# A change to a kernel

A Trainium2 kernel in raw Bass. Each change is traced through the code before it is run; then its result is given, and at the end why.

## The inputs

The reference program's inputs, by name, type and shape:

~~~text
L0_attn_x: float32 [16, 512, 128]
L0_attn_Wq: float32 [1024, 128]
L0_attn_Wk: float32 [256, 128]
L0_attn_Wv: float32 [256, 128]
L0_attn_Wo: float32 [128, 1024]
L0_attn_qA: float32 [8, 128]
L0_attn_qB: float32 [1024, 8]
L0_attn_kA: float32 [8, 128]
L0_attn_kB: float32 [256, 8]
L0_attn_vA: float32 [8, 128]
L0_attn_vB: float32 [256, 8]
L0_attn_oA: float32 [8, 1024]
L0_attn_oB: float32 [128, 8]
L0_ffn_router_w: float32 [128, 64]
L0_ffn_router_b: float32 [64]
L0_ffn_w1: float32 [64, 128, 32]
L0_ffn_b1: float32 [64, 32]
L0_ffn_w2: float32 [64, 32, 128]
L0_ffn_b2: float32 [64, 128]
L0_ffn_sw1: float32 [2, 128, 256]
L0_ffn_sb1: float32 [2, 256]
L0_ffn_sw2: float32 [2, 256, 128]
L0_ffn_sb2: float32 [2, 128]
~~~

## The kernel

This version passes the check below. Parts that the changes do not touch are left out, as marked.

~~~python
from contextlib import ExitStack
import concourse.bass as bass
from concourse import mybir
F32 = mybir.dt.float32
F32R = mybir.dt.float32r
ALU = mybir.AluOpType
ACT = mybir.ActivationFunctionType
AX_X = mybir.AxisListType.X
P = 128
NQ, NKV, HD, RANK = 16, 4, 64, 8
HALF = HD // 2
NE, EH, TOPK = 64, 32, 8
ES, HS = 2, 256
EPS = 1e-5
LORA_SCALE = 16 / RANK
QK_SCALE = HD ** -0.5
class Batch:
    def __init__(self, const, reg=None):
        self.const, self.reg = const, reg
        self.parity = const % 2
    def plus(self, n):
        return Batch(self.const + n, self.reg)
    def index(self):
        return self.const if self.reg is None else self.reg * 2 + self.const
    def nth(self, per_batch, k):
        base = self.const * per_batch + k
        return base if self.reg is None else self.reg * (2 * per_batch) + base
    def has(self, per_batch, k):
        return self.const * per_batch + k > 0
def layer_program(nc, ctx, args, x1_dram, out):
    (x, Wq, Wk, Wv, Wo, qA, qB, kA, kB, vA, vB, oA, oB, router_w, router_b,
     w1, b1, w2, b2, sw1, sb1, sw2, sb2, cos_t, sin_t, ident_d, sel_d, sel_m_d, one_hot_d, low_rows_d, spread_d) = args
    NB, S, D = x.shape
    TT = S // P
    PAIRS = NQ // 2
    GP = PAIRS // NKV
    PERIODS = PAIRS * TT // 2
    AHEAD = 5
    ALL = NB * PERIODS
    QKV = (NQ + 2 * NKV) * HD
    OCH = QKV // P
    PROJ = TT * (QKV // 512)
    EC = NE * EH // P
    EPC = P // EH
    SC = ES * HS // P
    CHUNKS = EC + SC
    LEAD = 4
    RING = LEAD + 1
    assert D == P and S == 512 and NB % 2 == 0 and NB >= 4 and CHUNKS % RING == 0
    assert (2 * (NB - 1)) % 3 == 0 and PERIODS == 16
    def sb(name, shape, dt=F32):
        return ctx.enter_context(nc.sbuf_tensor(name, shape, dt))
    def psum(name):
        return ctx.enter_context(nc.psum_tensor(name, [P, 512], F32))
    def sem(name):
        return ctx.enter_context(nc.semaphore(name))
    def next_tensor():
        return (nc.sbuf_base + 31) // 32 * 32
# ... lines 59 to 69 left out
    wqkv_hi = sb("wqkv_hi", [P, QKV], F32R)
    wqkv_lo = sb("wqkv_lo", [P, QKV], F32R)
    at_work = next_tensor()
    xt_hi = sb("xt_hi", [P, S], F32R)
    xt_lo = sb("xt_lo", [P, S], F32R)
# ... lines 75 to 82 left out
    O_RING = PAIRS + 2
    o_t = sb("o_t", [P, O_RING, S])
    wo_hi = sb("wo_hi", [P, PAIRS, D], F32R)
    wo_lo = sb("wo_lo", [P, PAIRS, D], F32R)
    o_hi = sb("o_hi", [P, 2, S], F32R)
    o_lo = sb("o_lo", [P, 2, S], F32R)
# ... lines 89 to 108 left out
    def over(start, *tensors):
        placed = []
        for name, shape, dt in tensors:
            placed.append(nc.alloc_sbuf_tensor_at(name, shape, dt, offset=start))
            size = 4
            for n in shape[1:]:
                size *= n
            start += size
        return placed
# ... lines 118 to 178 left out
    ps_pair = [ctx.enter_context(nc.psum_tensor(f"ps_pair{i}", [P, 2, 512], F32)) for i in range(2)]
    ps_out = psum("ps_out")
    ps_prep = psum("ps_prep")
    ps_post = psum("ps_post")
# ... lines 183 to 199 left out
    max_done = sem("max_done")
    max_turned = sem("max_turned")
    max_ready = sem("max_ready")
    pv_done = sem("pv_done")
    add_done = sem("add_done")
    half_added = sem("half_added")
    sums_done = sem("sums_done")
    o_copied = sem("o_copied")
    x_loaded = sem("x_loaded")
    prep_pe = sem("prep_pe")
    prep_free = sem("prep_free")
    prep_dve = sem("prep_dve")
    prep_stat = sem("prep_stat")
    prep_rstd = sem("prep_rstd")
    prep_chain = sem("prep_chain")
    post_chain = sem("post_chain")
    xt_hi_done = sem("xt_hi_done")
    roped = sem("roped")
    rope_sum = sem("rope_sum")
    stacked_hi = sem("stacked_hi")
    stacked = sem("stacked")
    spread_done = sem("spread_done")
    y_turned = sem("y_turned")
    inv_done = sem("inv_done")
    inv_hi_done = sem("inv_hi_done")
    inv_lo_done = sem("inv_lo_done")
    scaled = sem("scaled")
    o_high = sem("o_high")
    o_low = sem("o_low")
    projected = sem("projected")
    y_copied = sem("y_copied")
    post_stat = sem("post_stat")
    post_rstd = sem("post_rstd")
    x_again_loaded = sem("x_again_loaded")
    post_dve = sem("post_dve")
    x1_done = sem("x1_done")
    x1_stored = sem("x1_stored")
    loaded_small = sem("loaded_small")
    loaded_w1 = sem("loaded_w1")
    loaded_w2 = sem("loaded_w2")
    loaded_spread = sem("loaded_spread")
    set_pe2 = sem("set_pe2")
    set_act2 = sem("set_act2")
    set_dve2 = sem("set_dve2")
    xe_loaded = sem("xe_loaded")
    norm_dve = sem("norm_dve")
    norm_stat = sem("norm_stat")
    norm_rstd = sem("norm_rstd")
    norm_chain = sem("norm_chain")
    ye_chain = sem("ye_chain")
    prep_pe2 = sem("prep_pe2")
    xe_copied = sem("xe_copied")
    split_dve = sem("split_dve")
    route_dve = sem("route_dve")
    route_exp = sem("route_exp")
    weight_ready = sem("weight_ready")
    up_done = sem("up_done")
    activated = sem("activated")
    weighted = sem("weighted")
    gated_hi_done = sem("gated_hi_done")
    gated_lo_done = sem("gated_lo_done")
# ... lines 261 to 269 left out
    def step(s):
        t = s // 2 % PERIODS
        return t // 2, 2 * (t % 2) + s % 2
    def q_of(b, pair, part):
        return q_block[(2 * b + pair // 4) % 3][:, part, pair % 4, :]
    def tile_and_columns(n):
        return (n, 2) if n < TT else ((n - TT) % TT, (n - TT) // TT)
    PROJ_AT = [r for r in range(PERIODS - 1) if r % 4 != 3]
    TURN_AT = [((r + 1, 3), (r + 2, 2), (r + 1, 3))[r % 4] for r in PROJ_AT[:-1]] + [(PERIODS, 3)]
# ... lines 279 to 281 left out
        if n + 1 < PROJ:
            first_jobs.append(("proj", n + 1))
        first_jobs.append(("turn", n))
    prep_jobs = {(4 * g - 2, 3): ("max", g, 0) for g in range(1, ALL // 4)}
    for c in range(1, NB):
        first = (c - 1) * PERIODS
        prep_jobs[first - 1, 3] = ("x", c, 0)
        for n in range(PROJ):
            prep_jobs[first + PROJ_AT[n], 1] = ("proj", c, n)
            prep_jobs[first + TURN_AT[n][0], TURN_AT[n][1]] = ("turn", c, n)
    prep_order = sorted(prep_jobs)
    assert len(prep_order) == ALL // 4 - 1 + (NB - 1) * (1 + 2 * PROJ)
    counted = [(0,) + job for job in first_jobs] + [(c, kind, n) for kind, c, n in (prep_jobs[at] for at in prep_order) if kind != "max"]
    position = {job: k for k, job in enumerate(counted)}
    def prepared(c, job):
        return position[(c,) + job] + 1
    def job_at(t, side):
        return prep_jobs.get((t, side), (None, 0, 0))
    def prep_bank(c, job):
        if c == 0 and job[0] == "proj":
            return half_bank[job[1] % 3]
        if c == 0 and job[0] == "turn":
            return (half_bank[3], ps_sum[:])[job[1] % 2]
        return ps_prep[:]
    X_STATS, X_NORM = 13, 14
    INV_HI = 1
    SPREAD = 2
    O_SPLIT = 5
    O_PROJ = 6
    Y_COPY, Y_NORMED = 14, 15
    def spread_at(r, side):
        pair = 2 * (r - SPREAD) + (side == 4)
        return pair if 0 <= pair < PAIRS else None
    def spread_bank(pair, alone):
        return half_bank[pair % 4] if alone else ps_post[:]
    def lora_of(o):
        return 0 if o < 8 else 1 if o < 10 else 2
    ROUTER_AT = {"stats": -8, "out": -6, "turn": -4, "split": -3, "logits": -2, "shift": -1, "exp": 0, "probs": 1,
                 "top": 2, "match": 3, "pick": 4, "weigh": 5, "low": 6, "turn_weights": 9, "copy": 10}
    ROUTER_FIRST = {"stats": 0, "out": 2, "turn": 4, "split": 5, "logits": 5, "shift": 6, "exp": 7, "probs": 8,
                    "top": 9, "match": 10, "pick": 11, "weigh": 12, "low": 13, "turn_weights": 14, "copy": 14}
    Y_TURN, Y_STATS, Y_NORM, Y_SUM = 2, 7, 9, 11
    ROUTE_PE = 3
    ROUTE = 11
    A_BIAS, A_BIAS_SPLIT, A_W1_SPLIT, A_SPREAD_COPY, A_W2_SPLIT = 1, 2, 3, 8, 9
    A_STATS, A_NORM, A_TURN, A_LOGITS, A_SHIFT, A_PICK, A_TURN_W = 10, 11, 12, 12, 13, 14, 15
    PIECES = CHUNKS * P // 512
    SET_DVE = 4 + 4 * PIECES
    x_tiles = x.rearrange("b (t p) d -> p (b t) d", p=P)
    x1_tiles = x1_dram.rearrange("b (t p) d -> p (b t) d", p=P)
    out_tiles = out.rearrange("b (t p) d -> p (b t) d", p=P)
    block = ctx.enter_context(nc.Block())
    def slots(slot):
        for n in range(NB):
            slot(Batch(n), left=NB - 1 - n, first=n == 0)
    def routed(b, c, stage):
        at = ROUTER_AT[stage]
        if b.const == 0 and c == ROUTER_FIRST[stage]:
            return Batch(1)
        if at < 0 and c == at + CHUNKS and b.const + 2 < NB:
            return b.plus(2)
        if at >= 0 and c == at and b.const > 0 and b.const + 1 < NB:
            return b.plus(1)
        return None
    @block.sync
    def _(sp):
# ... lines 348 to 366 left out
        def load_x(c):
            sp.wait_ge(prep_dve, c.nth(1, 0))
            sp.dma_start(x_in[:], x_tiles[:, bass.ds(c.index() * TT, TT), :]).then_inc(x_loaded, 16)
        def store_x1(a):
            sp.wait_ge(x1_done, a.nth(1, 1))
            sp.dma_start(x1_tiles[:, bass.ds(a.index() * TT, TT), :], x1).then_inc(x1_stored, 16)
        def load_x_again(a):
            if a.has(1, 0):
                sp.wait_ge(x1_done, a.nth(1, 0))
            sp.dma_start(x_again[:], x_tiles[:, bass.ds(a.index() * TT, TT), :]).then_inc(x_again_loaded, 16)
        def load_x1(c):
            sp.wait_ge(norm_dve, c.nth(1, 0))
            sp.dma_start(x_in[:], x1_tiles[:, bass.ds(c.index() * TT, TT), :]).then_inc(xe_loaded, 16)
        def load_again(a):
            if a.has(1, 0):
                sp.wait_ge(out_done, a.nth(1, 0))
            sp.dma_start(xe_again[:], x1_tiles[:, bass.ds(a.index() * TT, TT), :]).then_inc(xe_again_loaded, 16)
        def store(a):
            sp.wait_ge(out_done, a.nth(1, 1))
            sp.dma_start(out_tiles[:, bass.ds(a.index() * TT, TT), :], out_sb[:]).then_inc(out_stored, 16)
        def load_experts():
            sp.wait_ge(stacked, PROJ * NB)
            sp.dma_start(w1_sb[:, 0:EC * P].rearrange("d (e h) -> d e h", e=NE), w1.rearrange("e d h -> d e h")).then_inc(loaded_w1, 16)
            sp.dma_start(w1_sb[:, EC * P:CHUNKS * P].rearrange("d (e h) -> d e h", e=ES), sw1.rearrange("e d h -> d e h")).then_inc(loaded_w1, 16)
            sp.dma_start(w2_sb[:, 0:EC * D].rearrange("p (c d) -> p c d", d=D), w2.rearrange("(c e) h d -> (e h) c d", e=EPC)).then_inc(loaded_w2, 16)
            sp.dma_start(w2_sb[:, EC * D:CHUNKS * D].rearrange("p (c d) -> p c d", d=D), sw2.rearrange("e (c h) d -> h (e c) d", h=P)).then_inc(loaded_w2, 16)
        def load_spread():
            sp.wait_ge(pv_done, ALL - PERIODS)
            sp.dma_start(spread_raw[:], spread_d).then_inc(loaded_spread, 16)
        def load_first_x1():
            sp.wait_ge(x1_stored, 16)
            sp.wait_ge(set_dve2, 4 + 2 * PIECES)
            sp.dma_start(x_in[:], x1_tiles[:, 0:TT, :]).then_inc(xe_loaded, 16)
        def slot(b, left=0, first=False):
            if left >= 2:
                load_x(b.plus(2))
            if not left:
                load_experts()
                load_spread()
                load_first_x1()
            if not first:
                load_x_again(b.plus(-1))
                store_x1(b.plus(-1))
        def experts_slot(b, left=0, first=False):
            if left >= 2:
                load_x1(b.plus(2))
            if not first:
                load_again(b.plus(-1))
                store(b.plus(-1))
# ... lines 416 to 428 left out
    def _(pool):
# ... lines 430 to 432 left out
        def rstd_of(which, b, stat, done, chain, chain_value):
            pool.wait_ge(stat, b.nth(1, 1))
            nc.gpsimd.tensor_tensor(rstd[:, which, :], mean_var[:, which, :, 1], eps[:], ALU.add).then_inc(chain, 1)
            pool.wait_ge(chain, chain_value)
            nc.gpsimd.tensor_tensor(rstd[:, which, :], rstd[:, which, :], minus_half[:], ALU.pow).then_inc(done, 1)
# ... lines 438 to 450 left out
        def add_probs(t):
# ... lines 452 to 457 left out
            if t % 2 == 0:
                nc.gpsimd.tensor_tensor(total, probs[:, at, :, :], probs[:, at + 1, :, :], ALU.add).then_inc(add_done, 1)
            else:
                pool.wait_ge(exp_done, 2 * t + 1)
                pool.wait_ge(add_done, t)
                nc.gpsimd.tensor_tensor(total, total, probs[:, at, :, :], ALU.add).then_inc(half_added, 1)
                pool.wait_ge(exp_done, 2 * t + 2)
                pool.wait_ge(half_added, t // 2 + 1)
                nc.gpsimd.tensor_tensor(total, total, probs[:, at + 1, :, :], ALU.add).then_inc(add_done, 1)
        def out_low(a, pair):
            n = a * PAIRS + pair
            pool.wait_ge(o_high, n + 1)
            if n >= 2:
                pool.wait_ge(projected, n - 1)
            nc.gpsimd.tensor_tensor(o_lo[:, n % 2, :], o_t[:, n % O_RING, :], o_hi[:, n % 2, :].bitcast(F32),
                                    ALU.subtract).then_inc(o_low, 1)
        def gate_lo(b, c):
            pool.wait_ge(gated_hi_done, b.nth(CHUNKS, c + 1))
            if b.has(CHUNKS, c + 1 - RING):
                pool.wait_ge(down_done, b.nth(CHUNKS, c + 1 - RING))
            nc.gpsimd.tensor_tensor(gated_lo[:, c % RING, :], gated[:, c % RING, :], gated_hi[:, c % RING, :].bitcast(F32),
                                    ALU.subtract).then_inc(gated_lo_done, 1)
        def slot(b):
            for r in range(PERIODS):
# ... lines 482 to 492 left out
                if kind == "proj":
                    rotate(c, n)
        def experts_slot(b, left=0, first=False):
            for c in range(CHUNKS):
                if c + LEAD < CHUNKS:
                    gate_lo(b, c + LEAD)
                elif left:
                    gate_lo(b.plus(1), c + LEAD - CHUNKS)
                n = routed(b, c, "stats")
                if n:
                    rstd_of(2, n, norm_stat, norm_rstd, norm_chain, n.const + 1)
                if not first and c == Y_STATS:
                    rstd_of(3, b.plus(-1), post_stat2, post_rstd2, ye_chain, b.const)
# ... lines 506 to 512 left out
        for pair in range(PAIRS):
# ... lines 514 to 520 left out
    def _(act):
        def x_hi(c):
            act.wait_ge(prep_pe, prepared(c, ("x", 0)))
            nc.scalar.activation(xt_hi[:], ps_prep[:], ACT.Copy).then_inc(xt_hi_done, 1)
        def stack_hi(c, n):
            tt, col = tile_and_columns(n)
            cols = slice(tt * P, tt * P + P)
            act.wait_ge(prep_pe, prepared(c, ("turn", n)))
            bank = prep_bank(c, ("turn", n))
            if col < 2:
# ... lines 531 to 536 left out
            if c >= 2 and tt == 0:
                act.wait_ge(st_done, 2 * (c - 1) * PERIODS)
            nc.scalar.activation(k_pair[c % 2][:, :, 0, cols], bank.rearrange("p (h t) -> p h t", h=NKV), ACT.Copy).then_inc(stacked_hi, 1)
        def exp(s):
            act.wait_ge(st_done, s + 1)
            t = s // 2
            if s % 2 == 0 and t >= 2:
                act.wait_ge(pv_done, t - 1)
                act.wait_ge(add_done, t - 1)
            nc.scalar.activation(probs[:, s % 4, :, :], ps_pair[s % 2][:], ACT.Exp).then_inc(exp_done, 1)
        def copy_max(g):
            act.wait_ge(max_turned, g + 1)
            nc.scalar.activation(max_rows[:, g % 2, :], ps_prep[:], ACT.Copy).then_inc(max_ready, 1)
        def copy_out(n):
            act.wait_ge(pv_done, 2 * n + 2)
            if n >= O_RING:
                act.wait_ge(o_low, n + 1 - O_RING)
            nc.scalar.activation(o_t[:, n % O_RING, :], ps_out[:], ACT.Copy).then_inc(o_copied, 1)
        def inverse_hi(a):
            act.wait_ge(inv_done, a + 1)
            nc.scalar.activation(inv_hi[:], inv_sum[:], ACT.Copy).then_inc(inv_hi_done, 1)
        def out_hi(a, pair):
            n = a * PAIRS + pair
            act.wait_ge(scaled, n + 1)
            if n >= 2:
                act.wait_ge(projected, n - 1)
            nc.scalar.activation(o_hi[:, n % 2, :], o_t[:, n % O_RING, :], ACT.Copy).then_inc(o_high, 1)
        def copy_y(a):
            act.wait_ge(projected, (a + 1) * PAIRS)
            if a > 0:
                act.wait_ge(x1_stored, 16 * a)
            nc.scalar.activation(y_t[:], ps_post[:], ACT.Copy).then_inc(y_copied, 1)
        def copy_xe(c):
            act.wait_ge(prep_pe2, c.nth(ROUTE_PE, 1))
            if c.has(2, 0):
                act.wait_ge(split_dve, c.nth(2, 0))
            nc.scalar.activation(xe_t[:], ps_prep[:], ACT.Copy).then_inc(xe_copied, 1)
        def activate(b, c):
            act.wait_ge(up_done, b.nth(CHUNKS, c + 1))
            if c < EC:
                if b.has(EC, max(c + 1 - RING, 0)):
                    act.wait_ge(weighted, b.nth(EC, max(c + 1 - RING, 0)))
                dst = hidden
            else:
                act.wait_ge(gated_lo_done, b.nth(CHUNKS, c + 1 - RING))
                dst = gated
            nc.scalar.activation(dst[:, c % RING, :], ps_hidden[c % 2], ACT.Silu, bias=bias_cols[:, c:c + 1]).then_inc(activated, 1)
        def gate_hi(b, c):
            if c < EC:
                act.wait_ge(weighted, b.nth(EC, c + 1))
            else:
                act.wait_ge(activated, b.nth(CHUNKS, c + 1))
            if b.has(CHUNKS, c + 1 - RING):
                act.wait_ge(down_done, b.nth(CHUNKS, c + 1 - RING))
            nc.scalar.activation(gated_hi[:, c % RING, :], gated[:, c % RING, :], ACT.Copy).then_inc(gated_hi_done, 1)
        def exponentials(c):
            act.wait_ge(route_dve, c.nth(ROUTE, 3))
            nc.scalar.activation(expo[:], logits[:], ACT.Exp).then_inc(route_exp, 1)
        def copy_ye(b):
            act.wait_ge(down_done, b.nth(CHUNKS, CHUNKS))
            if b.has(1, 0):
                act.wait_ge(post_pe2, b.nth(1, 0))
            nc.scalar.activation(ye_t[:], ps_y[b.parity][:], ACT.Identity, bias=sb2_sum[:, 0:1]).then_inc(ye_copied, 1)
        def slot(b):
            last = b == NB - 1
            for r in range(PERIODS):
# ... lines 603 to 628 left out
                if t % 2 == 0 and t > 0:
                    copy_out(t // 2 - 1)
        def experts_slot(b, left=0, first=False):
            for c in range(CHUNKS):
                if c + LEAD < CHUNKS:
# ... lines 634 to 670 left out
        for n in range(PROJ):
            if n == 1:
                act.wait_ge(set_pe, 5)
                nc.scalar.activation(wo_fold[:, 0, :], ps_out[:], ACT.Copy)
                nc.scalar.activation(wo_fold[:, 1, :], ps_post[:], ACT.Copy).then_inc(set_act, 1)
            stack_hi(0, n)
        copy_max(0)
# ... lines 678 to 682 left out
        for pair in range(PAIRS):
# ... lines 684 to 694 left out
    def _(dve):
        def variance(which, src, stat):
            for t in range(TT):
                nc.vector.bn_stats(stats[:, which, t, :], src[:, t, :])
            dve.drain()
            for t in range(TT):
                last = nc.vector.bn_aggr(mean_var[:, which, t, :], stats[:, which, t, :])
            last.then_inc(stat, 1)
        def normalise(which, out, src, t):
            return nc.vector.tensor_scalar(out[:, t, :], src[:, t, :], mean_var[:, which, t, 0:1], rstd[:, which, t:t + 1],
                                           ALU.subtract, ALU.mult)
        def norm_x(c):
            dve.wait_ge(x_loaded, c.nth(16, 16))
            variance(0, x_in, prep_stat)
        def norm_x_out(c):
            dve.wait_ge(prep_rstd, c + 1)
            if c > 0:
                dve.wait_ge(prep_pe, prepared(c - 1, ("x", 0)))
            for t in range(TT):
                last = normalise(0, x_norm, x_in, t)
            last.then_inc(prep_dve, 1)
        def x_lo(c):
            dve.wait_ge(xt_hi_done, c + 1)
            nc.vector.tensor_tensor(xt_lo[:], ps_prep[:], xt_hi[:].bitcast(F32), ALU.subtract).then_inc(prep_free, 1)
        def rope_products(c, n):
            (tt, col), r = tile_and_columns(n), n % 2
            dve.wait_ge(prep_pe, prepared(c, ("proj", n)))
            width = 512 if col < 2 else NKV * HD
            bank = prep_bank(c, ("proj", n))
            src = bank[:, 0:width].rearrange("p (h i) -> p h i", i=HALF)
            cs = cos_sb[:, tt, :].unsqueeze(1).to_broadcast([P, width // HALF, HALF])
            sn = sin_sb[:, tt, :].unsqueeze(1).to_broadcast([P, width // HALF, HALF])
            nc.vector.tensor_tensor(rope_c[r][:, 0:width].rearrange("p (h i) -> p h i", i=HALF), src, cs, ALU.mult)
            if col == 2:
                if c >= 2:
                    dve.wait_ge(pv_done, (c - 1) * PERIODS)
                nc.vector.tensor_copy(v_sb[c % 2][:, tt, :], bank[:, width:512])
            dst = rope_s[r][:, 0:512] if col < 2 else rope_c[r][:, width:512]
            nc.vector.tensor_tensor(dst.rearrange("p (h i) -> p h i", i=HALF), src, sn,
                                    ALU.mult).then_inc(roped, 1)
        def stack_lo(c, n):
            tt, col = tile_and_columns(n)
            cols = slice(tt * P, tt * P + P)
            bank = prep_bank(c, ("turn", n))
            dve.wait_ge(stacked_hi, c * PROJ + n + 1)
            if col < 2:
                q = q_block[(2 * c + col) % 3]
                nc.vector.tensor_tensor(q[:, 1, :, cols], bank.rearrange("p (h t) -> p h t", h=4), q[:, 0, :, cols].bitcast(F32),
                                        ALU.subtract).then_inc(stacked, 1)
                return
            heads = k_pair[c % 2][:, :, :, cols]
            nc.vector.tensor_tensor(heads[:, :, 1, :], bank.rearrange("p (h t) -> p h t", h=NKV), heads[:, :, 0, :].bitcast(F32),
                                    ALU.subtract).then_inc(stacked, 1)
        def maxima(u):
            c, i = u // 2, u % 2
            group, pair, qt = c // 4, c % PERIODS // 2, 2 * (c % 2) + i
            dve.wait_ge(s_done, u + 1)
            if c % 4 == 0 and i == 0 and group >= 2:
                dve.wait_ge(max_turned, group - 1)
            nc.vector.reduce_max(neg_max[:, group % 2, qt, pair % GP:P:HD], ps_pair[i][:], AX_X, negate=True).then_inc(max_done, 1)
        def inverse(a):
            dve.wait_ge(sums_done, (a + 1) * PAIRS)
            nc.vector.reciprocal(inv_sum[:], ps_sum[:, 0:S // 2]).then_inc(inv_done, 1)
        def inverse_lo(a):
            dve.wait_ge(inv_hi_done, a + 1)
            nc.vector.scalar_tensor_tensor(inv_split[:], inv_hi[:].bitcast(F32), low_rows[:, 0:1], inv_sum[:],
                                           ALU.mult, ALU.add).then_inc(inv_lo_done, 1)
        def scale_out(a, pair, alone=False):
            n = a * PAIRS + pair
            dve.wait_ge(spread_done, n + 1)
            dve.wait_ge(o_copied, n + 1)
            nc.vector.tensor_tensor(o_t[:, n % O_RING, :], o_t[:, n % O_RING, :], spread_bank(pair, alone), ALU.mult).then_inc(scaled, 1)
        def y_stats(a):
            dve.wait_ge(y_turned, a + 1)
            variance(1, ps_post[:].rearrange("p (t d) -> p t d", t=TT), post_stat)
        def y_norm(a):
            dve.wait_ge(post_rstd, a + 1)
            for t in range(TT):
                last = normalise(1, x1, ps_post[:].rearrange("p (t d) -> p t d", t=TT), t)
            last.then_inc(post_dve, 1)
        def residual(a):
            dve.wait_ge(post_dve, a + 1)
            dve.wait_ge(x_again_loaded, 16 * (a + 1))
            nc.vector.tensor_tensor(x1, x1, x_again[:], ALU.add).then_inc(x1_done, 1)
        def norm_xe(c):
            dve.wait_ge(xe_loaded, c.nth(16, 16))
            variance(2, x_in, norm_stat)
        def norm_xe_out(c):
            dve.wait_ge(norm_rstd, c.nth(1, 1))
            if c.has(ROUTE_PE, 1 - ROUTE_PE):
                dve.wait_ge(prep_pe2, c.nth(ROUTE_PE, 1 - ROUTE_PE))
            for t in range(TT):
                last = normalise(2, x_norm, x_in, t)
            last.then_inc(norm_dve, 1)
        def split_x(c):
            dve.wait_ge(xe_copied, c.nth(1, 1))
            if c.has(CHUNKS, -CHUNKS):
                dve.wait_ge(up_done, c.nth(CHUNKS, -CHUNKS))
            nc.vector.tensor_copy(xe_hi[c.parity][:], xe_t[:]).then_inc(split_dve, 1)
            dve.wait_ge(split_dve, c.nth(2, 1))
            nc.vector.tensor_tensor(xe_lo[c.parity][:], xe_t[:], xe_hi[c.parity][:].bitcast(F32), ALU.subtract).then_inc(split_dve, 1)
        def per_token(k):
            return small[:, k, :].unsqueeze(2).to_broadcast([P, TT, NE])
        def shift_logits(c):
            dve.wait_ge(prep_pe2, c.nth(ROUTE_PE, 2))
            bias = router_bias[:].unsqueeze(1).to_broadcast([P, TT, NE])
            nc.vector.tensor_tensor(logits[:], ps_prep[:, 0:TT * NE].rearrange("p (t e) -> p t e", t=TT), bias, ALU.add).then_inc(route_dve, 1)
            dve.wait_ge(route_dve, c.nth(ROUTE, 1))
            nc.vector.reduce_max(small[:, 0, :], logits[:], AX_X, negate=True).then_inc(route_dve, 1)
            dve.wait_ge(route_dve, c.nth(ROUTE, 2))
            nc.vector.tensor_tensor(logits[:], logits[:], per_token(0), ALU.add).then_inc(route_dve, 1)
        def probabilities(c):
            dve.wait_ge(route_exp, c.nth(1, 1))
            nc.vector.reduce_sum(small[:, 1, :], expo[:], AX_X).then_inc(route_dve, 1)
            dve.wait_ge(route_dve, c.nth(ROUTE, 4))
            nc.vector.reciprocal(small[:, 2, :], small[:, 1, :]).then_inc(route_dve, 1)
            dve.wait_ge(route_dve, c.nth(ROUTE, 5))
            nc.vector.tensor_tensor(expo[:], expo[:], per_token(2), ALU.mult).then_inc(route_dve, 1)
        def top(c):
            dve.drain()
            for t in range(TT):
                last = nc.vector.max(top8[:, t, :], expo[:, t, :])
            last.then_inc(route_dve, 1)
        def match(c):
            dve.wait_ge(route_dve, c.nth(ROUTE, 7))
            nc.vector.reduce_sum(small[:, 3, :], top8[:], AX_X)
            for t in range(TT):
                last = nc.vector.match_replace(chosen[:, t, :], top8[:, t, :], expo[:, t, :], -1.0)
            last.then_inc(route_dve, 1)
        def pick(c):
            dve.wait_ge(route_dve, c.nth(ROUTE, 8))
            nc.vector.scalar_tensor_tensor(weights[:], chosen[:], 0.0, expo[:], ALU.is_lt, ALU.mult)
            nc.vector.reciprocal(small[:, 4, :], small[:, 3, :]).then_inc(route_dve, 1)
        def weigh(c):
            dve.wait_ge(route_dve, c.nth(ROUTE, 9))
            nc.vector.tensor_tensor(weights[:], weights[:], per_token(4), ALU.mult).then_inc(route_dve, 1)
            dve.wait_ge(route_dve, c.nth(ROUTE, 10))
            if c.has(ROUTE_PE, 0):
                dve.wait_ge(prep_pe2, c.nth(ROUTE_PE, 0))
            nc.vector.tensor_copy(weight_split[:, :, 0, :].bitcast(F32R), weights[:]).then_inc(weight_ready, 1)
        def weigh_lo(c):
            dve.wait_ge(weight_ready, c.nth(2, 1))
            nc.vector.tensor_tensor(weight_split[:, :, 1, :], weights[:], weight_split[:, :, 0, :], ALU.subtract).then_inc(weight_ready, 1)
        def copy_weights(c):
            dve.wait_ge(prep_pe2, c.nth(ROUTE_PE, 3))
            if c.has(CHUNKS, -CHUNKS):
                dve.wait_ge(down_done, c.nth(CHUNKS, -CHUNKS))
            nc.vector.tensor_copy(weight_t[c.parity][:], ps_prep[:]).then_inc(route_dve, 1)
        def weigh_hidden(b, c):
            dve.wait_ge(activated, b.nth(CHUNKS, c + 1))
            if b.has(CHUNKS, c + 1 - RING):
                dve.wait_ge(gated_lo_done, b.nth(CHUNKS, c + 1 - RING))
            nc.vector.tensor_tensor(gated[:, c % RING, :], hidden[:, c % RING, :], ps_weight[c % 3], ALU.mult).then_inc(weighted, 1)
        def ye_stats(a):
            dve.wait_ge(post_pe2, a.nth(1, 1))
            variance(3, ps_y[a.parity][:].rearrange("p (t d) -> p t d", t=TT), post_stat2)
        def ye_norm(a):
            dve.wait_ge(post_rstd2, a.nth(1, 1))
            if a.has(16, 0):
                dve.wait_ge(out_stored, a.nth(16, 0))
            for t in range(TT):
                last = normalise(3, out_sb, ps_y[a.parity][:].rearrange("p (t d) -> p t d", t=TT), t)
            last.then_inc(post_dve2, 1)
        def ye_sum(a):
            dve.wait_ge(post_dve2, a.nth(1, 1))
            dve.wait_ge(xe_again_loaded, a.nth(16, 16))
            nc.vector.tensor_tensor(out_sb[:], out_sb[:], xe_again[:], ALU.add).then_inc(out_done, 1)
        ROUTER = [("stats", norm_xe), ("out", norm_xe_out), ("split", split_x), ("shift", shift_logits), ("probs", probabilities),
                  ("top", top), ("match", match), ("pick", pick), ("weigh", weigh), ("low", weigh_lo), ("copy", copy_weights)]
        def split_weights(raw, hi, lo, loaded, piece, done_before):
            if piece == 0:
                dve.wait_ge(loaded, 32)
            cols = slice(512 * piece, 512 * piece + 512)
            nc.vector.tensor_copy(hi[:, cols], raw[:, cols]).then_inc(set_dve2, 1)
            dve.wait_ge(set_dve2, done_before + 2 * piece + 1)
            nc.vector.tensor_tensor(lo[:, cols], raw[:, cols], hi[:, cols].bitcast(F32), ALU.subtract).then_inc(set_dve2, 1)
        def ahead(r):
            if r == A_BIAS_SPLIT:
                dve.wait_ge(loaded_small, 7 * 16)
                dve.wait_ge(set_act2, 1)
                nc.vector.tensor_tensor(sb2_sum[:], bias_cols[:, CHUNKS:CHUNKS + 1], bias_cols[:, CHUNKS + 1:CHUNKS + 2], ALU.add).then_inc(set_dve2, 1)
                nc.vector.tensor_copy(b2_hi[:], b2_sb[:]).then_inc(set_dve2, 1)
                dve.wait_ge(set_dve2, 2)
                nc.vector.tensor_tensor(b2_lo[:], b2_sb[:], b2_hi[:].bitcast(F32), ALU.subtract).then_inc(set_dve2, 1)
            if A_W1_SPLIT <= r < A_W1_SPLIT + PIECES:
                split_weights(w1_sb, w1_hi, w1_lo, loaded_w1, r - A_W1_SPLIT, 3)
            if r == A_SPREAD_COPY:
                dve.wait_ge(loaded_spread, 16)
                dve.wait_ge(st_done, 2 * (ALL - PERIODS // 2))
                nc.vector.tensor_copy(spread[:], spread_raw[:]).then_inc(set_dve2, 1)
            if A_W2_SPLIT <= r < A_W2_SPLIT + PIECES:
                split_weights(w2_sb, w2_hi, w2_lo, loaded_w2, r - A_W2_SPLIT, 4 + 2 * PIECES)
            if r == A_STATS:
                norm_xe(Batch(0))
            if r == A_NORM:
                norm_xe_out(Batch(0))
            if r == A_TURN:
                split_x(Batch(0))
            if r == A_SHIFT:
                probabilities(Batch(0))
            if r == A_PICK:
                top(Batch(0))
                match(Batch(0))
                pick(Batch(0))
                weigh(Batch(0))
                weigh_lo(Batch(0))
            if r == A_TURN_W:
                copy_weights(Batch(0))
        def slot(b):
            last = b == NB - 1
            for r in range(PERIODS):
                t = b * PERIODS + r
                if b > 0 and spread_at(r - 1, 4) is not None:
                    scale_out(b - 1, spread_at(r - 1, 4))
                kind, c, n = job_at(t - 1, 3)
                if kind == "turn":
                    stack_lo(c, n)
                if kind == "x" and t > 0:
                    x_lo(c)
                if r == Y_NORMED and b > 0:
                    y_stats(b - 1)
                if last and r == A_SHIFT:
                    shift_logits(Batch(0))
                if b > 0 and spread_at(r, 1) is not None:
                    scale_out(b - 1, spread_at(r, 1))
                kind, c, n = job_at(t, 1)
                if kind == "proj":
                    rope_products(c, n)
                if t + AHEAD < ALL:
                    maxima(2 * (t + AHEAD))
                    maxima(2 * (t + AHEAD) + 1)
                kind, c, n = job_at(t, 2)
                if kind == "turn":
                    stack_lo(c, n)
                if b > 0 and r == 0:
                    inverse(b - 1)
                if b > 0 and r == INV_HI:
                    inverse_lo(b - 1)
                if r == X_STATS and b + 2 < NB:
                    norm_x(Batch(b + 2))
                if r == X_NORM and b + 2 < NB:
                    norm_x_out(b + 2)
                if r == Y_NORMED and b > 0:
                    y_norm(b - 1)
                    residual(b - 1)
                if last:
                    ahead(r)
        def experts_slot(b, left=0, first=False):
            for c in range(CHUNKS):
                if c + LEAD < EC:
                    weigh_hidden(b, c + LEAD)
                elif left and c + LEAD >= CHUNKS:
                    weigh_hidden(b.plus(1), c + LEAD - CHUNKS)
                for name, stage in ROUTER:
                    n = routed(b, c, name)
                    if n:
                        stage(n)
                if not first and c == Y_STATS:
                    ye_stats(b.plus(-1))
                if not first and c == Y_NORM:
                    ye_norm(b.plus(-1))
                if not first and c == Y_SUM:
# ... lines 957 to 964 left out
        for n in range(3):
            cols = slice(512 * n, 512 * n + 512)
            dve.wait_ge(set_act, 2 + n)
            nc.vector.tensor_copy(wqkv_hi[:, cols], w_fold[:, n, :]).then_inc(set_dve, 1)
            dve.wait_ge(set_dve, 2 + 2 * n)
            nc.vector.tensor_tensor(wqkv_lo[:, cols], w_fold[:, n, :], wqkv_hi[:, cols].bitcast(F32), ALU.subtract).then_inc(set_dve, 1)
        norm_x(Batch(1))
        for n in range(PROJ + 2):
# ... lines 973 to 976 left out
        dve.wait_ge(set_act, 5)
        nc.vector.tensor_copy(wo_hi[:].rearrange("p (a c) d -> p a (c d)", a=2), wo_fold).then_inc(set_dve, 1)
        dve.wait_ge(set_dve, 8)
        nc.vector.tensor_tensor(wo_lo[:].rearrange("p (a c) d -> p a (c d)", a=2), wo_fold,
                                wo_hi[:].rearrange("p (a c) d -> p a (c d)", a=2).bitcast(F32), ALU.subtract).then_inc(set_dve, 1)
        norm_x_out(1)
        for u in range(2 * AHEAD):
# ... lines 984 to 989 left out
        for pair in range(PAIRS):
# ... lines 991 to 1001 left out
    def _(pe):
        mm, turn = nc.tensor.matmul, nc.tensor.transpose
        def turn_x(c):
            pe.wait_ge(prep_dve, c + 1)
            for t in range(TT):
                last = turn(ps_prep[:, t * P:(t + 1) * P], x_norm[:, t, :], ident[:])
            last.then_inc(prep_pe, 1)
        def wait_first_free(job):
            kind, n = job
            if kind == "proj" and n == 0:
                pe.wait_ge(prep_free, 1)
            if kind == "proj" and n >= 3:
                pe.wait_ge(roped, n - 2)
            if kind == "turn" and n >= 2:
                pe.wait_ge(stacked, n - 1)
        def wait_prep_free(t, side):
            k = prep_order.index((t, side))
            if k == 0:
                pe.wait_ge(stacked, PROJ)
                return
            wait_prep_read(prep_jobs[prep_order[k - 1]])
        def wait_prep_read(job):
            kind, c, n = job
            if kind == "x":
                pe.wait_ge(prep_free, c + 1)
            if kind == "max":
                pe.wait_ge(max_ready, c + 1)
            if kind == "proj":
                pe.wait_ge(roped, c * PROJ + n + 1)
            if kind == "turn":
                pe.wait_ge(stacked, c * PROJ + n + 1)
        def do_job(c, job):
# ... lines 1034 to 1038 left out
            if job[0] == "proj":
                rows, cols = slice(tt * P, tt * P + P), slice(col * 512, col * 512 + 512)
                mm(bank, xt_hi[:, rows], wqkv_hi[:, cols], start=True, stop=False)
                mm(bank, xt_hi[:, rows], wqkv_lo[:, cols], start=False, stop=False)
                mm(bank, xt_lo[:, rows], wqkv_hi[:, cols], start=False, stop=True).then_inc(prep_pe, 1)
            else:
                pe.wait_ge(rope_sum, c * PROJ + n + 1)
                src = (rope_c if col < 2 else rope_s)[n % 2]
                for h in range(4):
                    last = turn(bank[:, h * P:(h + 1) * P], src[:, h * P:(h + 1) * P], ident[:])
                last.then_inc(prep_pe, 1)
        def scores(u, ahead=True):
            c, i = u // 2, u % 2
            b, pair, qt = c // PERIODS, c % PERIODS // 2, 2 * (c % 2) + i
            if pair % (PAIRS // 2) == 0:
                pe.wait_ge(stacked, b * PROJ + TT + (TT if pair else 0) + qt + 1)
            if ahead:
                pe.wait_ge(exp_done, u - 2 * AHEAD + 1)
            elif c > 0:
                pe.wait_ge(max_done, u - 1)
            q, k = q_of(b, pair, 0), k_pair[b % 2]
            for j in range(2):
                rows = slice(j * HD, j * HD + HD)
                last = mm(ps_pair[i][:, j, :], q[rows, qt * P:(qt + 1) * P], k[rows, pair // GP, 0, :], start=True, stop=True)
            last.then_inc(s_done, 1)
        def turn_max(g):
            pe.wait_ge(max_done, 8 * (g + 1))
            for qt in range(TT):
                last = turn(ps_prep[:, qt * P:(qt + 1) * P], neg_max[:, g % 2, qt, :], ident[:])
            last.then_inc(max_turned, 1)
# ... lines 1069 to 1089 left out
        def attend(t):
            b = t // PERIODS
            pe.wait_ge(exp_done, 2 * t + 2)
            if t % 2 == 0 and t > 0:
                pe.wait_ge(o_copied, t // 2)
            for s in (2 * t, 2 * t + 1):
                pair, kt = step(s)
                for j in range(2):
                    kv = pair // GP
                    last = mm(ps_out[HD * j:HD * j + HD, :], v_sb[b % 2][:, kt, kv * HD:(kv + 1) * HD], probs[:, s % 4, j, :],
                              start=(kt == 0), stop=(kt == TT - 1))
            last.then_inc(pv_done, 1)
        def row_sums(n):
            b, pair = n // PAIRS, n % PAIRS
            pe.wait_ge(add_done, 2 * n + 2)
            if pair == 0 and b > 0:
                pe.wait_ge(inv_done, b)
            for j in range(2):
                for half in range(2):
                    g = 32 * (2 * j + half)
                    last = mm(ps_sum[g:g + 32, 0:S // 2], one_hot[:, pair, :], probs_sum[:, n % 2, j, half * (S // 2):(half + 1) * (S // 2)],
                              start=(pair == 0), stop=(pair == PAIRS - 1))
            last.then_inc(sums_done, 1)
        def spread_inverse(a, pair, alone=False):
            if pair == 0:
                pe.wait_ge(inv_lo_done, a + 1)
                if not alone and a > 0:
                    pe.wait_ge(post_dve, a)
            elif not alone:
                pe.wait_ge(scaled, a * PAIRS + pair)
            elif pair >= 4:
                pe.wait_ge(scaled, a * PAIRS + pair - 3)
            bank = spread_bank(pair, alone)
            for half in range(2):
                last = mm(bank[:, half * (S // 2):(half + 1) * (S // 2)], sel[:, pair, half, :], inv_split[:], start=True, stop=True)
            last.then_inc(spread_done, 1)
        def project(a, pair, alone=False):
            n = a * PAIRS + pair
            if pair == 0 and not alone:
                pe.wait_ge(scaled, a * PAIRS + PAIRS)
            if pair == 0 and alone:
                pe.wait_ge(post_dve, a)
            pe.wait_ge(o_low, n + 1)
            mm(ps_post[:], wo_hi[:, pair, :], o_hi[:, n % 2, :], start=(pair == 0), stop=False)
            mm(ps_post[:], wo_lo[:, pair, :], o_hi[:, n % 2, :], start=False, stop=False)
            mm(ps_post[:], wo_hi[:, pair, :], o_lo[:, n % 2, :], start=False, stop=(pair == PAIRS - 1)).then_inc(projected, 1)
        def turn_y(a):
            pe.wait_ge(y_copied, a + 1)
            for t in range(TT):
                last = turn(ps_post[:, t * P:(t + 1) * P], y_t[:, t * P:(t + 1) * P], ident[:])
            last.then_inc(y_turned, 1)
        def turn_xe(c):
            pe.wait_ge(norm_dve, c.nth(1, 1))
            if c.has(ROUTE, 0):
                pe.wait_ge(route_dve, c.nth(ROUTE, 0))
            for t in range(TT):
                last = turn(ps_prep[:, t * P:(t + 1) * P], x_norm[:, t, :], ident[:])
            last.then_inc(prep_pe2, 1)
        def make_logits(c):
            pe.wait_ge(xe_copied, c.nth(1, 1))
            for t in range(TT):
                last = mm(ps_prep[:, t * NE:(t + 1) * NE], xe_t[:, t * P:(t + 1) * P], router_sb[:], start=True, stop=True)
            last.then_inc(prep_pe2, 1)
        def turn_weights(c):
            pe.wait_ge(weight_ready, c.nth(2, 2))
            for t in range(TT):
                last = turn(ps_prep[:, t * P:(t + 1) * P], weight_split[:, t, :, :].rearrange("p a e -> p (a e)"), ident[:])
            last.then_inc(prep_pe2, 1)
        def up(b, c):
            if c == 0:
                pe.wait_ge(split_dve, b.nth(2, 2))
                pe.wait_ge(route_dve, b.nth(ROUTE, ROUTE))
            if b.has(CHUNKS, c - 1):
                pe.wait_ge(activated, b.nth(CHUNKS, c - 1))
            if c < EC:
                if b.has(EC, max(c - 2, 0)):
                    pe.wait_ge(weighted, b.nth(EC, max(c - 2, 0)))
# ... lines 1167 to 1170 left out
            mm(out, w1_hi[:, cols], xe_lo[b.parity][:], start=False, stop=False)
            mm(out, w1_lo[:, cols], xe_hi[b.parity][:], start=False, stop=True).then_inc(up_done, 1)
        def down(b, c):
            out = ps_y[b.parity][:]
# ... lines 1175 to 1184 left out
            pe.wait_ge(gated_lo_done, b.nth(CHUNKS, c + 1))
            mm(out, w2_hi[:, c * D:(c + 1) * D], gated_lo[:, c % RING, :], start=False, stop=(c == CHUNKS - 1)).then_inc(down_done, 1)
        def turn_ye(a):
            pe.wait_ge(ye_copied, a.nth(1, 1))
            for t in range(TT):
                last = turn(ps_y[a.parity][:, t * P:(t + 1) * P], ye_t[:, t * P:(t + 1) * P], ident[:])
            last.then_inc(post_pe2, 1)
        def prepare(t, side):
            kind, c, n = job_at(t, side)
            if kind is None:
                return
            wait_prep_free(t, side)
            if kind == "max":
                turn_max(c)
            else:
                do_job(c, (kind, n))
        def ahead(r, side):
            if side == 1 and r == A_BIAS:
                pe.wait_ge(loaded_small, 7 * 16)
                pe.wait_ge(stacked, PROJ * NB)
                turn(ps_prep[:, 0:CHUNKS + ES], bias_rows[:], ident[0:CHUNKS + ES, 0:CHUNKS + ES]).then_inc(set_pe2, 1)
            if side == 1 and r == A_BIAS + 1:
                pe.wait_ge(set_act2, 1)
            if side == 1 and r == A_TURN:
                pe.wait_ge(max_ready, 4 * NB)
                turn_xe(Batch(0))
            if side == 2 and r == A_LOGITS:
                make_logits(Batch(0))
            if side == 1 and r == A_TURN_W:
                turn_weights(Batch(0))
        def slot(b):
            for r in range(PERIODS):
                t = b * PERIODS + r
                scores_t(2 * t)
                scores_t(2 * t + 1)
                if b > 0 and spread_at(r, 1) is not None:
                    spread_inverse(b - 1, spread_at(r, 1))
                if b == NB - 1:
                    ahead(r, 1)
                prepare(t, 1)
                if b > 0 and O_PROJ <= r < O_PROJ + PAIRS:
                    project(b - 1, r - O_PROJ)
                if t + AHEAD < ALL:
                    scores(2 * (t + AHEAD))
                    scores(2 * (t + AHEAD) + 1)
                prepare(t, 2)
                if t > 0:
                    attend(t - 1)
                if t % 2 == 0 and t > 0:
                    row_sums(t // 2 - 1)
                prepare(t, 3)
                if b > 0 and r == Y_COPY:
                    turn_y(b - 1)
                if b > 0 and spread_at(r, 4) is not None:
                    spread_inverse(b - 1, spread_at(r, 4))
                if b == NB - 1:
                    ahead(r, 2)
        def experts_slot(b, left=0, first=False):
            for c in range(CHUNKS):
                down(b, c)
                if c + LEAD < CHUNKS:
                    up(b, c + LEAD)
                elif left:
                    up(b.plus(1), c + LEAD - CHUNKS)
                n = routed(b, c, "turn")
                if n:
                    turn_xe(n)
                n = routed(b, c, "logits")
                if n:
                    make_logits(n)
                n = routed(b, c, "turn_weights")
                if n:
                    turn_weights(n)
                if not first and c == Y_TURN:
                    turn_ye(b.plus(-1))
        pe.wait_ge(ident_loaded, 16)
# ... lines 1261 to 1296 left out
        for pair in range(PAIRS + 3):
# ... lines 1298 to 1308 left out
def layer_kernel(nc, x, Wq, Wk, Wv, Wo, qA, qB, kA, kB, vA, vB, oA, oB, router_w, router_b,
                 w1, b1, w2, b2, sw1, sb1, sw2, sb2, cos_t, sin_t, ident_d, sel_d, sel_m_d, one_hot_d, low_rows_d, spread_d, out):
    x1_dram = nc.dram_tensor("x_after_attention", x.shape, F32, kind="Internal").ap()
    with ExitStack() as ctx:
        layer_program(nc, ctx, (x, Wq, Wk, Wv, Wo, qA, qB, kA, kB, vA, vB, oA, oB, router_w, router_b,
                                w1, b1, w2, b2, sw1, sb1, sw2, sb2, cos_t, sin_t, ident_d, sel_d, sel_m_d, one_hot_d, low_rows_d,
                                spread_d), x1_dram, out)
_INS = ['L0_attn_x', 'L0_attn_Wq', 'L0_attn_Wk', 'L0_attn_Wv', 'L0_attn_Wo', 'L0_attn_qA', 'L0_attn_qB', 'L0_attn_kA',
# ... lines 1317 to 1322 left out
    def tiled(a):
        return np.ascontiguousarray(a.astype(np.float32).reshape(seq // P, P, HALF).transpose(1, 0, 2))
    pairs, row = NQ // 2, np.arange(P)
# ... lines 1326 to 1341 left out
def kernel(**inputs):
# ... lines 1343 to 1350 left out
    args = [nc.dram_tensor(name, a.shape, _mybir.dt.from_np(a.dtype), kind="ExternalInput").ap()
            for name, a in arrays.items()]
    args.append(nc.dram_tensor("out_0_dram", shape, _mybir.dt.float32, kind="ExternalOutput").ap())
# ... lines 1354 to 1357 left out
~~~

## The check

Each version is built for the chip and then run in the instruction-level simulator with its race detector on. The run must end, and the outputs must be finite and agree with the reference within bounds. A version can fail by a data race, a semaphore race, a deadlock, NaN or inf, wrong values, a read of memory that it has not written, or a refusal by the build. The simulator fills memory that was never written with NaN and refuses most reads of bytes that still belong to an earlier tile.

## Change 1, to the kernel above

~~~diff
--- before.py
+++ after.py
@@ -1133,6 +1133,28 @@
             mm(ps_post[:], wo_hi[:, pair, :], o_hi[:, n % 2, :], start=(pair == 0), stop=False)
             mm(ps_post[:], wo_lo[:, pair, :], o_hi[:, n % 2, :], start=False, stop=False)
             mm(ps_post[:], wo_hi[:, pair, :], o_lo[:, n % 2, :], start=False, stop=(pair == PAIRS - 1)).then_inc(projected, 1)
+        def project_both(t, a, pair):
+            kind, c, n = job_at(t, 1)
+            at = a * PAIRS + pair
+            (tt, col), bank = tile_and_columns(n), prep_bank(c, (kind, n))
+            tokens, cols = slice(tt * P, tt * P + P), slice(col * 512, col * 512 + 512)
+            top, bottom = slice(0, HD), slice(HD, P)
+            wait_prep_free(t, 1)
+            if pair == 0:
+                pe.wait_ge(scaled, at + PAIRS)
+            pe.wait_ge(o_low, at + 1)
+            inward = [(xt_hi, wqkv_hi), (xt_hi, wqkv_lo), (xt_lo, wqkv_hi)]
+            outward = [(wo_hi, o_hi), (wo_lo, o_hi), (wo_hi, o_lo)]
+            for turn_no, (rows_in, rows_out) in enumerate(((top, bottom), (bottom, top))):
+                for term in range(3):
+                    xt, w = inward[term]
+                    wo, o = outward[term]
+                    first, end = turn_no == 0 and term == 0, turn_no == 1 and term == 2
+                    last_in = mm(bank, xt[rows_in, tokens], w[rows_in, cols], start=first, stop=end)
+                    last_out = mm(ps_post[:], wo[rows_out, pair, :], o[rows_out, at % 2, :], start=first and pair == 0,
+                                  stop=end and pair == PAIRS - 1)
+            last_in.then_inc(prep_pe, 1)
+            last_out.then_inc(projected, 1)
         def turn_y(a):
             pe.wait_ge(y_copied, a + 1)
             for t in range(TT):
@@ -1221,9 +1243,13 @@
                     spread_inverse(b - 1, spread_at(r, 1))
                 if b == NB - 1:
                     ahead(r, 1)
-                prepare(t, 1)
-                if b > 0 and O_PROJ <= r < O_PROJ + PAIRS:
-                    project(b - 1, r - O_PROJ)
+                outward = b > 0 and O_PROJ <= r < O_PROJ + PAIRS
+                if outward and job_at(t, 1)[0] == "proj":
+                    project_both(t, b - 1, r - O_PROJ)
+                else:
+                    prepare(t, 1)
+                    if outward:
+                        project(b - 1, r - O_PROJ)
                 if t + AHEAD < ALL:
                     scores(2 * (t + AHEAD))
                     scores(2 * (t + AHEAD) + 1)
~~~

### Trace

1. The diff has two hunks.
 - Hunk 1 adds `project_both(t, a, pair)` on TensorE. It reads `xt_hi`/`xt_lo`, `wqkv_hi`/`wqkv_lo`, `wo_hi`/`wo_lo` and `o_hi`/`o_lo`. It writes `ps_prep` (through `prep_bank`) and `ps_post`, waits on the prep read semaphore, `scaled` and `o_low`, and increments `prep_pe` and `projected`.
 - Hunk 2, in `slot(b)` of TensorE, calls it when `6 <= r < 14`, `b > 0` and `job_at(t, 1)` is a "proj". All other periods keep `prepare(t, 1)` and `project`.

2. When does it run? `PROJ_AT` is 0, 1, 2, 4, 5, 6, 8, 9, 10, 12, 13, 14, which are 12 entries, and `PROJ = 4 * 3 = 12`. Inside 6..13 the hits are r = 6, 8, 9, 10, 12, 13, giving n = 5, 6, 7, 8, 9, 10 and pair = 0, 2, 3, 4, 6, 7. At r = 7 and 11 there is no side-1 proj, so `project` runs with pairs 1 and 5. For b = NB-1 no side-1 "proj" exists and every pair takes `project`. For b = 0 `outward` is false. Every pair is projected once and every job done once, so both counters keep their totals.

3. Which batch is prepared? `first = (c - 1) * PERIODS`, so in slot b the job has c = b+1, which is at least 2 here. `prep_bank` therefore returns `ps_prep[:]`. The two outputs are separate banks, `ps_prep` and `ps_post`, each [128, 512] fp32, which is one 2 KiB bank.

4. Are the sums complete? Trip 0 takes contraction rows 0-63 for the inward product and 64-127 for the outward one; trip 1 swaps them. Each product gets hi·hi, hi·lo and lo·hi on both halves. That is the old K=128 sum regrouped. `first` is true once, so the inward group has one `start=True`, at turn 0 term 0. The outward one has it only at pair 0, which is r = 6. The second half never restarts either bank. Values close if the writes land one after another.

5. Are operands legal? Each pair of operands starts at the same partition, 0 or 64, with K = 64, M = 128 and N = 512. `wo[rows_out, pair, :]` is [64, 128] and `o[rows_out, at % 2, :]` is [64, 512]. Start partitions 0 and 64 are valid row tile positions. `scores` already issues K=64 products of F32R tensors. No refusal is visible.

6. Are waits kept? The old path waited through `wait_prep_free(t, 1)`, and the new one calls it too. For r = 6 the old `project` waited `scaled >= a*PAIRS + PAIRS`; the new wait is `at + PAIRS` with pair 0, the same number. `o_low >= at + 1` equals the old `n + 1`. `do_job` is partly left out, so a further wait in it cannot be compared. `xt_hi` and `xt_lo` were already ordered for this c by `prep_free`, met when n = 0 followed the "x" job.

7. Can the new wait order hang? The inward product now waits for `o_low` too. At r = 6 it needs all eight `scaled`. The last spread is side 4 of r = 5, and DVE runs its `scale_out` at the top of r = 6, before `rope_products` there. So DVE does not need the inward result first. `out_low` for pair p needs `projected >= n - 1`, which is pair p-2, issued at TensorE's period p+4, before period p+6. Where ACT and Pool call `out_hi` and `out_low` is left out; `O_SPLIT = 5` against `O_PROJ = 6` suggests one period earlier for `out_hi`. No cycle appears in the printed lines.

8. Does one increment cover all writes? `last_in` is on rows 64-127, while the turn-0 inward products ran on rows 0-63. The Trainium skill's TensorE page states that matmuls start and complete in program order, across row tiles too, so an increment on the last one is sound. `scores` relies on the same fact with its two row halves and one `s_done`. The consumers `rope_products` and `copy_y` are covered by this.

9. Do two row tiles write one bank without a wait? The issue order around the swap is:
 - I2: inward, rows 0-63, into `ps_prep`
 - O2: outward, rows 64-127, into `ps_post`
 - I3: inward, rows 64-127, into `ps_prep`
 - O3: outward, rows 0-63, into `ps_post`

 I2 and I3 hit the same bank and all four quadrants from disjoint row tiles. O2 and O3 do the same in `ps_post`. Nothing but queue order stands between either pair.

10. Does queue order suffice? The Trainium skill's PSUM page says that different row tiles may not access one bank at the same time, that software must synchronise them, and that such writes into one bank × quadrant raise a collision or give wrong sums. The defence is the interleave. I3 shares rows with O2 and so must follow it on those rows. O2 was issued after I2, and O3 follows I3. That keeps the streaming phases apart. It does not prove that I2's drain has ended: I2 and O2 start a few ns apart, and I3 may stream as soon as O2's last column has entered, while about 128 cycles of drain remain. I2's last `ps_prep` writes and I3's first ones are then nearly adjacent. Step 8's completion order says I2 finishes before I3 finishes, not before I3 begins to write.

11. How does the earlier code treat this? In `scores` the row halves j = 0 and 1 go to `ps_pair[i][:, j, :]`, two banks. `attend` and `row_sums` use column tiles of one bank, which is permitted. The printed `do_job` and `project` products use all 128 rows, so consecutive writes to their bank share rows. The new function is the first visible place where disjoint row tiles write one bank with no wait between. At r = 6 this happens at the swap in both banks, and it repeats in every `project_both`.

12. Other neighbours: a full-height product or transpose after `project_both` overlaps both row tiles and is ordered by them. The preceding `scores_t` is left out; its target is presumably a pair bank. Reads of `o_hi`/`o_lo` slot `at % 2` are released by `projected`, placed on the last outward product, and completion order covers the earlier reads. No buffer grows and no memory is newly unwritten.

13. Weighing. Arithmetic, counts, shapes and waits close. The riskiest access is I3 into `ps_prep` after I2, and its twin O3 after O2, with no semaphore between different row tiles. Queue order with the interleave may be accepted as sufficient, which would mean a pass. The stated rule asks for software synchronisation, and a detector that checks bank conflicts between row tiles would report it at the first `project_both`, b = 1, r = 6. The forecast leans to that bank conflict, with a pass as the near alternative and a hang through the left-out call sites well behind.

Verdict before the run: it fails with a data race (chance of passing: 42 in 100).

### Result

The version failed with a data race.

~~~text
PsumBankConflict: PSUM bank conflict (core 0): PE WRITE(ps_prep) and the earlier PE WRITE(ps_prep) both use PSUM bank 5, partitions 0-31, and nothing orders them: the earlier instruction is PE instruction #909 and engine PE is only synchronized with PE instructions through #888. PSUM collision: two Tensor Engine matmuls from different row tiles (stationary operands at SBUF partitions 0 and 64, tiling mode 64x128) write the same PSUM bank quadrant (partitions 0-127 and 0-127) without ordering. The PE array runs different row tiles of one tiling mode concurrently; on trn2 this is NRT error 1004 (PSUM_COLLISION) at 4 or more fp32 columns per matmul and silently wrong sums at 1-2 columns.
Prior Instruction I-15058 :  PE Matmult out=[dt.float32@ps_prep_set:[[512, 128], [1, 512]]] in=[dt.float32r@wqkv_hi_set:[[1536, 64], [1, 512]], dt.float32r@xt_lo_set+128:[[512, 64], [1, 128]]] start_tensor_calc=False stop_tensor_calc=False tile_size=(64, 128) tile_position=(0, 0) 
Current Instruction I-15060 :  PE Matmult out=[dt.float32@ps_prep_set:[[512, 128], [1, 512]]] in=[dt.float32r@wqkv_hi_set+98304:[[1536, 64], [1, 512]], dt.float32r@xt_hi_set+32896:[[512, 64], [1, 128]]] start_tensor_calc=False stop_tensor_calc=False tile_size=(64, 128) tile_position=(64, 0) 
~~~

## Trying a fix

Steps 9 and 10 found this: I-15058 is the final turn-0 inward product (`xt_lo`, row tile 0), I-15060 the first turn-1 one (row tile 64), both in `ps_prep`. A completion wait must separate the turns. Successive calls meet likewise in `ps_post`, so `projected` is awaited there.

~~~diff
--- before.py
+++ after.py
@@ -228,4 +228,5 @@
     o_low = sem("o_low")
     projected = sem("projected")
+    first_rows_done = sem("first_rows_done")
     y_copied = sem("y_copied")
     post_stat = sem("post_stat")
@@ -1143,8 +1144,13 @@
             if pair == 0:
                 pe.wait_ge(scaled, at + PAIRS)
+            else:
+                pe.wait_ge(projected, at)
+            packed = [k for k, r in enumerate(PROJ_AT) if O_PROJ <= r < O_PROJ + PAIRS]
             pe.wait_ge(o_low, at + 1)
             inward = [(xt_hi, wqkv_hi), (xt_hi, wqkv_lo), (xt_lo, wqkv_hi)]
             outward = [(wo_hi, o_hi), (wo_lo, o_hi), (wo_hi, o_lo)]
             for turn_no, (rows_in, rows_out) in enumerate(((top, bottom), (bottom, top))):
+                if turn_no == 1:
+                    pe.wait_ge(first_rows_done, a * len(packed) + packed.index(n) + 1)
                 for term in range(3):
                     xt, w = inward[term]
@@ -1154,4 +1160,6 @@
                     last_out = mm(ps_post[:], wo[rows_out, pair, :], o[rows_out, at % 2, :], start=first and pair == 0,
                                   stop=end and pair == PAIRS - 1)
+                if turn_no == 0:
+                    last_out.then_inc(first_rows_done, 1)
             last_in.then_inc(prep_pe, 1)
             last_out.then_inc(projected, 1)
~~~

The increment on the final turn-0 outward product covers all six turn-0 products, so both banks are quiet before the row tiles swap. `packed` is 5 to 10, six calls per batch, giving counts 1 to 6, then 7 onward. Both new waits count increments that TensorE issued earlier, so they add no cycle. Remaining risks are the left-out call sites and how a full-height `project` is judged after a half-height product. Chance of passing: 84 in 100.

The patched version passed the check.

The run confirms that completion waits between the row tiles satisfy the check; the patched version was not run on a chip. The patch cures the fault: `first_rows_done` waits before either bank's row tiles swap, and the paired products stay. It gives up overlap across the swap. The `projected` wait was not tested alone. It is redundant at r = 10, where the prep wait reaches a later transpose. At r = 9 the printed prep wait reaches only the last inward product, but `scores` follows the call at r = 8 and writes the pair banks, which `maxima` must read before they are reused. If `scores_t`, which is left out, waits for that read, its wait already covers the last outward product, so the run does not show that `projected` was needed.

## Why change 1 failed

The rule is in the Trainium skill's PSUM page: different row tiles may not write one bank at the same time, and software must order them. Before the change, the printed products of `do_job` and `project` used all 128 rows, and the one printed transpose on fewer rows, that of `bias_rows` in `ahead`, starts at partition 0, so no two disjoint row tiles are seen to meet there. A chip is exposed too: that page measured error 1004 for such writes at 4 or more columns, and these have 512. This exact interleave was not run on one.

The trace in hindsight. The forecast was right. Steps 9 and 10 decided it, naming the bank, the swap and the missing wait. Step 12's "is ordered by them" (full-height products after the call) has no stated source. The check passed the full-height `project` at r = 7, which gains no `projected` wait after the call at r = 6, but this does not test the claim: waits in the left-out `scores_t` may already order the two.

The added `projected` wait makes explicit the order at a boundary that step 12 did not list, whether or not `scores_t` orders it already: at r = 8 the last outward product uses rows 0-63, and at r = 9 the first one uses rows 64-127, both into `ps_post`.

Step 10's picture of drain against streaming is a guess; the failing run settles only that the checker rejects queue order between row tiles. Step 7 rested on left-out call sites for `out_hi` and `out_low`. The failing run stopped at the bank conflict and left the hang question open; the patched version, with the same `o_low` wait, ran to the end. Steps 6 and 12 also rested partly on left-out lines of `do_job` and on `scores_t`.

To carry over. When products on different row tiles write one PSUM bank, as when an accumulation is split along the contraction, check that before the second tile's first product a semaphore wait covers the first tile's last one, directly or through a later TensorE instruction; issue order and an interleaved product for another bank do not supply it.
